# A change to a kernel

A Trainium2 kernel in raw Bass. Each change is traced through the code before it is run; then its result is given, and at the end why.

## The inputs

The reference program's inputs, by name, type and shape:

~~~text
x: float32 [8, 512, 256]
ctx_1024: float32 [8, 1024, 256]
mask_1x1xSxS2_bk1: bool [1, 1, 512, 1024]
L0_xattn_w_q: float32 [256, 1024]
L0_xattn_w_k: float32 [256, 1024]
L0_xattn_w_v: float32 [256, 1024]
L0_xattn_w_o: float32 [1024, 256]
L0_ffn_kernel: float32 [256, 256]
L0_ffn_bias: float32 [256]
L0_ffn_a: float32 [256, 16]
L0_ffn_b: float32 [16, 256]
~~~

## The kernel

This version passes the check below. Parts that the changes do not touch are left out, as marked.

~~~python
import concourse.bass as bass
from concourse import mybir
from contextlib import ExitStack
fp32 = mybir.dt.float32
fp16 = mybir.dt.float16
i32 = mybir.dt.int32
u8 = mybir.dt.uint8
ALU = mybir.AluOpType
ACT = mybir.ActivationFunctionType
AX = mybir.AxisListType
P = 128
EPS = 1e-5
QMAX = 7.0
ROUND = 1.5 * 2.0 ** 23
LOWEST = -3.0e38
MASKED = -1.0e30
WINDOW = 160
REST = WINDOW - P
GROUP = P // REST
WS = 64.0
def xattn_ffn(nc, x, ctx_in, mask, w_q, w_k, w_v, w_o, kern, bias, lora_a, lora_b, out):
    B, S, D = x.shape
    K = ctx_in.shape[1]
    HD = w_q.shape[1]
    DH = 64
    H = HD // DH
    R = lora_a.shape[1]
    ST, KT, DT, HT = S // P, K // P, D // P, HD // P
    NG = H // GROUP
    SCALE = DH ** -0.5
    F_EXP = SCALE / (WS * WS)
# ... lines 32 to 39 left out
    with es:
        def sb(name, shape, dt=fp32):
            return es.enter_context(nc.sbuf_tensor(name, shape, dt))
        def sem(name):
            return es.enter_context(nc.semaphore(name))
        ident = sb("ident", [P, P])
# ... lines 46 to 56 left out
        mask_u8 = sb("mask_u8", [P, ST, K], u8)[:, :, :]
        flag = sb("flag", [P, 1], i32)
        span = sb("span", [P, 20])
        batch_row = sb("batch_row", [P, B, 2])
        key_rows = sb("key_rows", [P, B, 2], i32)
        wait_slot = sb("wait_slot", [P, 1])
        ARENA = 186 * 1024
        arena = sb("arena", [P, ARENA // 4])
        class Layout:
            def __init__(self):
                self.at = 0
            def take(self, shape, dt=fp32):
                n = 1
                for s in shape:
                    n *= s
                words = n if dt in (fp32, i32) else n // 2
                a = arena[:, self.at:self.at + words]
                self.at += words
                assert self.at * 4 <= ARENA, self.at * 4
                if dt != fp32:
                    a = a.bitcast(dt)
                names = [f"a{i}" for i in range(len(shape))]
                if len(shape) == 1:
                    return a
                return a.rearrange(f"p ({' '.join(names)}) -> p {' '.join(names)}",
                                   **{m: s for m, s in zip(names[1:], shape[1:])})
# ... lines 83 to 119 left out
        f_ffn_hi = f.take([DT, D], fp16)
        f_ffn_lo = f.take([DT, D], fp16)
        c_all = f.take([B, 2, D])
        c_in = f.take([2, D])
        x_in = f.take([ST, D])
        xn = f.take([ST, D])
        xT_hi = f.take([DT, S], fp16)
        xT_lo = f.take([DT, S], fp16)
        cT_hi = f.take([DT, 2, WINDOW], fp16)
        cT_lo = f.take([DT, 2, WINDOW], fp16)
        k_pair = f.take([HT, 2, WINDOW], fp16)
        q_pair_hi = f.take([HT, S], fp16)
        q_pair_lo = f.take([HT, S], fp16)
        f_k = [f.take([H, 2, WINDOW], fp16) for _ in range(2)]
# ... lines 134 to 154 left out
        x1 = f.take([D])
# ... lines 156 to 170 left out
        KEEP, REST_KEEP = 11, 12
        ps_a = es.enter_context(nc.psum_tensor("ps_a", [P, 2, 1024], fp32))
        gp_s = ps_a
        ps_b = [es.enter_context(nc.psum_tensor(f"ps_b{i}", [P, 512], fp32)) for i in range(4)]
# ... lines 175 to 232 left out
        gathered = [sem(f"gathered{i}") for i in range(2)]
        c_loaded = sem("c_loaded")
        f_chain = sem("f_chain")
        ln_var_made = sem("ln_var_made")
        ln_rstd_made = sem("ln_rstd_made")
        xn_made = sem("xn_made")
        item_made = sem("item_made")
        item_hi = sem("item_hi")
        item_done = sem("item_done")
        k_moved = sem("k_moved")
        q_moved = [sem(f"q_moved{i}") for i in range(NG)]
        scored = sem("scored")
        max_made = sem("max_made")
        exp_made = sem("exp_made")
        turned = sem("turned")
# ... lines 248 to 259 left out
        ITEMS = []
# ... lines 261 to 273 left out
        NI = len(ITEMS)
        assert NI % 2 == 0
        NU = ST * H
        TAIL = 5
        def item_evacuation(eng, kind, i, j, src, copy, scale_copy):
            if kind == "xT":
                return copy(g_xT[:, i, :], src[:, :])
            if kind == "cT":
                return copy(g_cT[:, i, j * 512:(j + 1) * 512], src[:, :])
            if kind == "q":
                return scale_copy(g_qT[:, i, :], src[:, :])
            if kind == "k":
                return copy(g_kT[:, i, j * 512:(j + 1) * 512], src[:, :])
            n = 512 // DH
            return copy(g_v[:, i, j * n:(j + 1) * n, 0:DH], src[:, :].rearrange("p (h d) -> p h d", h=n))
        NS = ST * NG
        NT = B * ST
        LAST = B * NS
        SLOTS = LAST + 2 * NG
        LANES = 3
        PROJ = [["c", "x0"], ["x1"], ["k0", "k1"], ["k2"],
                ["k3", "v0"], ["v1"], ["r0", "r1"], [],
                ["q0"], ["q1"], ["q2", "q3"], [],
                ["q4", "q5"], ["q6"], ["q7"], []]
        LATE = [[("o0", 1)], [("n", 2), ("o1", 1)], [("f", 2)], [("w", 1)]]
        K_TILES = 2
        ALL_PROJ = [i for slot in PROJ for i in slot]
        AHEAD = "q5"
        SPLIT = ("o0", "o1", "n")
        LOOP_AT, LOOP_END = 2 * NG, 2 * NG + 2 * NS * ((B - 2) // 2)
        def slot_items(k):
            proj = PROJ[k % NS] if k < LAST - NS else []
            late = [(name, k // NG - back) for name, back in LATE[k % NG] if 0 <= k // NG - back < NT]
            return proj, late
        def items_before(k):
            n = hi = len(ALL_PROJ)
            for j in range(k):
                proj, late = slot_items(j)
                n, hi = n + len(proj) + len(late), hi + len(proj) + sum(name in SPLIT for name, _ in late)
            return n, hi
        PAIR_ITEMS, PAIR_HI = [items_before(LOOP_AT + 2 * NS)[i] - items_before(LOOP_AT)[i] for i in range(2)]
        assert all(sum(map(len, slot_items(k))) <= LANES for k in range(SLOTS))
        assert PAIR_ITEMS % LANES == 0
        class Slot:
            def __init__(self, k, turn=None):
                self.k, self.turn = k, turn
                self.u, self.batch, self.par = k % NS, k // NS, k // NS % 2
                self.t, self.g = self.u // NG, self.u % NG
                self.proj, self.late = slot_items(k)
                self.norm_ahead = k < LAST - 2 * NS
            def before(self):
                return Slot(self.k - 1, self.turn)
            def bank(self, i):
                return (items_before(self.k)[0] + i) % LANES
            def per_pair(self, n, first):
                return first if self.turn is None else self.turn * n + first
            def slots(self, each, more=0):
                return self.per_pair(2 * NS * each, self.k * each + more)
            def batches(self, each, more):
                return self.per_pair(2 * each, self.batch * each + more)
            def tiles(self, tile, each, more):
                return self.per_pair(2 * ST * each, tile * each + more)
            def item(self, i, more=0):
                return self.per_pair(PAIR_ITEMS, items_before(self.k)[0] + i + more)
            def hi_item(self, i, more=0):
                return self.per_pair(PAIR_HI, items_before(self.k)[1] + i + more)
        def all_slots(eng, run):
            for k in range(SLOTS):
                run(Slot(k))
        class Start(Slot):
            def __init__(self):
                self.k, self.turn, self.batch, self.par, self.proj = -1, None, -1, 1, ALL_PROJ
            def item(self, i, more=0):
                return i + more
            hi_item = item
            def bank(self, i):
                return i % LANES
        W_ORDER = (1, 2, 0, 3)
        def split_low(eng, i):
            eng.wait_ge(scaled, W_ORDER.index(i) + 1)
            eng.tensor_tensor(w_lo[i], raw_w[i], w_hi[i], ALU.subtract).then_inc(split_lo[i], 1)
        def ffn_max(pool):
            pool.wait_ge(ffn_max_part, 1)
            nc.gpsimd.partition_all_reduce(ffn_scale[:, 1:2], ffn_scale[:, 0:1], P,
                                           bass.bass_isa.ReduceOp.max).then_inc(ffn_max_all, 1)
        def ffn_weights(dve):
            steps = [0]
            def link(ins):
                steps[0] += 1
                ins.then_inc(ffn_steps, 1)
                dve.wait_ge(ffn_steps, steps[0])
# ... lines 365 to 376 left out
        def fast_sp(sp):
            def move_keys(s, done):
                sp.wait_ge(item_done, done)
                dst = f_k[1 - s.par].rearrange("p (m e) i k -> p m e (i k)", e=2)
                src = k_pair.rearrange("p m i k -> p m (i k)")
                for half in range(2):
                    for e in range(2):
                        sp.dma_start(dst[half * DH:(half + 1) * DH, :, e, :],
                                     src[e * DH:(e + 1) * DH, :, :]).then_inc(k_moved, 16)
            def move_queries(s, done, grp):
                sp.wait_ge(item_done, done)
                dst = f_q[1 - s.par].rearrange("p (m e) q -> p m e q", e=2)
                m = slice(GROUP // 2 * grp, GROUP // 2 * (grp + 1))
                for e in range(2):
                    own, other = slice(e * DH, (e + 1) * DH), slice((1 - e) * DH, (2 - e) * DH)
                    sp.dma_start(dst[own, m, e, :], q_pair_hi[own, m, :]).then_inc(q_moved[grp], 16)
                    sp.dma_start(dst[other, m, e, :], q_pair_lo[own, m, :]).then_inc(q_moved[grp], 16)
            s = Start()
            sp.wait_ge(xn_made, ST)
            sp.dma_start(x_in, x_v[1]).then_inc(x_loaded, 16)
            move_keys(s, ALL_PROJ.index("k3") + 1)
            sp.wait_ge(gathered[1], 16 * 2 * (B - 1))
            sp.dma_start(c_in, c_all[:, 1]).then_inc(c_loaded, 16)
            for grp in range(NG):
                move_queries(s, ALL_PROJ.index(f"q{GROUP // 2 * (grp + 1) - 1}") + 1, grp)
            def slot(s):
                if "k3" in s.proj:
                    move_keys(s, s.item(len(s.proj)))
                if s.u == 8 and s.norm_ahead:
                    sp.wait_ge(xn_made, s.batches(ST, 2 * ST))
                    sp.dma_start(x_in, x_v[s.per_pair(2, s.batch + 2)]).then_inc(x_loaded, 16)
                    sp.dma_start(c_in, c_all[:, s.per_pair(2, s.batch + 2)]).then_inc(c_loaded, 16)
                for grp in range(NG):
                    if f"q{GROUP // 2 * (grp + 1) - 1}" in s.proj:
                        move_queries(s, s.item(len(s.proj)), grp)
                tile = s.k // NG
                if s.g == 2 and s.k < LAST:
                    if tile >= 2:
                        sp.wait_ge(t_var_made, s.tiles(tile, 1, -1))
                    sp.dma_start(x_res[:, tile % 2], xt_v[s.tiles(tile, 1, 0)]).then_inc(res_loaded[tile % 2], 16)
                if s.g == 3 and tile >= 2:
                    sp.wait_ge(out_made, s.tiles(tile, 1, -1))
                    sp.dma_start(outt_v[s.tiles(tile, 1, -2)], y[:, tile % 2]).then_inc(out_stored[tile % 2], 16)
            all_slots(sp, slot)
            for i in range(2):
                sp.wait_ge(out_stored[i], 16 * (B * ST // 2 + 1))
        def fast_pool(pool):
            for b in range(B):
                for j in range(2):
                    nc.gpsimd.indirect_dma_start(
                        out=c_in[:, j, :] if b == 0 else c_all[:, b, j, :], out_offset=None, in_=ctx_rows,
                        in_offset=bass.IndirectOffsetOnAxis(ap=key_rows[:, b, j:j + 1], axis=0)) \
                        .then_inc(gathered[min(b, 1)], 16)
            def norm(n):
                pool.wait_ge(ln_var_made, n)
                nc.gpsimd.tensor_tensor(ln_rstd, ln_var, neg_half[:, :], ALU.pow).then_inc(ln_rstd_made, 1)
            split_low(nc.gpsimd, 3)
            norm(2)
            def slot(s):
                if s.g == 0 and s.k >= 2 * NG:
                    tile = s.k // NG - 2
                    pool.wait_ge(t_var_made, s.tiles(tile, 1, 1))
                    nc.gpsimd.tensor_tensor(t_rstd, t_var, neg_half[:, 0:1], ALU.pow).then_inc(t_rstd_made, 1)
                    nc.gpsimd.tensor_tensor(x1b, x1, bias_all[:, :], ALU.add).then_inc(x1b_made, 1)
                if s.u == 11 and s.norm_ahead:
                    norm(s.batches(1, 3))
            all_slots(pool, slot)
        def fast_act(act):
            def item(s, i, name):
                par = 1 - s.par
                kind, j = name[0], int(name[1:] or 0)
                act.wait_ge(item_made, s.item(i, 1))
                bank = p_item[s.bank(i)]
                if kind == "c":
                    src = bank[:, :].rearrange("p (d t k) -> p d t k", d=DT, t=2)
                    nc.scalar.activation(cT_hi[:, :, :, 0:P], src, ACT.Copy)
                    ins = nc.scalar.activation(cT_hi[:, :, 0, P:WINDOW], src[:, :, 1, 0:P:GROUP], ACT.Copy)
                elif kind == "x":
                    ins = nc.scalar.activation(xT_hi[:, j, :], bank[:, :], ACT.Copy)
                elif kind == "k":
                    a, z = K_TILES * j, K_TILES * (j + 1)
                    if j == 0 and s.k >= 0:
                        act.wait_ge(k_moved, s.batches(64, 64))
                    ins = nc.scalar.activation(
                        k_pair[:, a:z, 0, :],
                        bank[:, 0:(z - a) * WINDOW].rearrange("p (m k) -> p m k", m=z - a), ACT.Copy)
                elif kind == "v":
                    n = H // 2
                    ins = nc.scalar.activation(v_hi[par][:, n * j:n * (j + 1), 0:DH],
                                               bank[:, :].rearrange("p (h d) -> p h d", h=n), ACT.Copy,
                                               scale=span[:, KEEP:KEEP + 1])
                elif kind == "r":
                    src = bank[:, :].rearrange("p (g e d) -> p g e d", e=GROUP, d=DH)
                    for e in range(GROUP):
                        ins = nc.scalar.activation(vr_hi[par][:, 2 * j:2 * j + 2, e, 0:DH], src[:, :, e, :],
                                                   ACT.Copy, scale=span[:, REST_KEEP + e:REST_KEEP + e + 1])
                else:
                    if j % 2 == 0 and s.k >= 0:
                        act.wait_ge(q_moved[j // 2], s.batches(64, 64))
                    ins = nc.scalar.activation(q_pair_hi[:, j, :], bank[:, :], ACT.Copy)
                ins.then_inc(item_hi, 1)
            def exps(s):
                act.wait_ge(max_made, s.slots(1, 2))
                for h in range(GROUP):
                    ins = nc.scalar.activation(probs[(s.k + 1) % 2][:, :, h],
                                               p_scores[:, h // 2, h % 2 * WINDOW:(h % 2 + 1) * WINDOW], ACT.Exp,
                                               bias=neg_max[:, 1, h:h + 1], scale=F_EXP)
                ins.then_inc(exp_made, 1)
            def tail_item(s, i, name):
                act.wait_ge(item_made, s.item(i, 1))
                bank = p_item[s.bank(i)]
                if name == "n":
                    ins = nc.scalar.activation(x2T_hi.rearrange("p t q -> p (t q)"), bank[:, 0:D], ACT.Copy)
                else:
                    m = slice(HT // 2 * int(name[1]), HT // 2 * (int(name[1]) + 1))
                    ins = nc.scalar.activation(oT_hi[:, m, :].rearrange("p t q -> p (t q)"), bank[:, :], ACT.Copy)
                ins.then_inc(item_hi, 1)
            s = Start()
            for i, name in enumerate(ALL_PROJ):
                item(s, i, name)
                if name == "k3":
                    act.wait_ge(ffn_made, 1)
                    nc.scalar.activation(f_ffn_hi, ffn_w[:, :, :], ACT.Copy).then_inc(split_hi, 1)
                if name == AHEAD:
                    exps(s)
            def slot(s):
                if s.k < LAST:
                    act.wait_ge(turned, s.slots(1, 1))
                    nc.scalar.activation(pT_hi[s.k % 2].rearrange("p h q -> p (h q)"),
                                         p_trans[:, 0:(GROUP + 1) * P], ACT.Copy).then_inc(pT_hi_made, 1)
                if s.k < LAST - 1:
                    exps(s)
                for i, name in enumerate(s.proj):
                    item(s, i, name)
                for i, (name, _) in enumerate(s.late):
                    if name in SPLIT:
                        tail_item(s, len(s.proj) + i, name)
            all_slots(act, slot)
        def fast_dve(dve):
            links = [0]
            def link(s, ins):
                links[0] += 1
                ins.then_inc(f_chain, 1)
                dve.wait_ge(f_chain, s.per_pair(PAIR_LINKS, links[0]))
            PAIR_LINKS = 2 * (NS * 2 + 2 * ST + 2)
# ... lines 522 to 524 left out
            def norm_stats(s, t, n):
                dve.wait_ge(x_loaded, n)
                ins = nc.vector.bn_stats(ln_stats[:, t, :], x_in[:, t, :])
                if t == ST - 1:
                    link(s, ins)
            def norm_var(s):
                nc.vector.memset(wait_slot[:, :], 0.0)
                for t in range(ST):
                    ins = nc.vector.bn_aggr(ln_mv[:, t, :], ln_stats[:, t, :])
                link(s, ins)
                nc.vector.tensor_scalar(ln_var, ln_mv[:, :, 1], EPS, None, ALU.add).then_inc(ln_var_made, 1)
            def norm_apply(t, n):
                dve.wait_ge(ln_rstd_made, n)
                nc.vector.tensor_scalar(xn[:, t, :], x_in[:, t, :], ln_mv[:, t, 0:1], ln_rstd[:, t:t + 1],
                                        ALU.subtract, ALU.mult).then_inc(xn_made, 1)
            def item(s, i, name):
                par = 1 - s.par
                kind, j = name[0], int(name[1:] or 0)
                dve.wait_ge(item_hi, s.hi_item(i, 1))
                bank = p_item[s.bank(i)]
                if kind == "c":
                    src = bank[:, :].rearrange("p (d t k) -> p d t k", d=DT, t=2)
                    nc.vector.tensor_tensor(cT_lo[:, :, :, 0:P], src, cT_hi[:, :, :, 0:P], ALU.subtract)
                    ins = nc.vector.tensor_tensor(cT_lo[:, :, 0, P:WINDOW], src[:, :, 1, 0:P:GROUP],
                                                  cT_hi[:, :, 0, P:WINDOW], ALU.subtract)
                elif kind == "x":
                    ins = nc.vector.tensor_tensor(xT_lo[:, j, :], bank[:, :], xT_hi[:, j, :], ALU.subtract)
                elif kind == "k":
                    a, z = K_TILES * j, K_TILES * (j + 1)
                    ins = nc.vector.tensor_tensor(
                        k_pair[:, a:z, 1, :],
                        bank[:, 0:(z - a) * WINDOW].rearrange("p (m k) -> p m k", m=z - a),
                        k_pair[:, a:z, 0, :], ALU.subtract)
                elif kind == "v":
                    n = H // 2
                    ins = nc.vector.scalar_tensor_tensor(
                        out=v_lo[par][:, n * j:n * (j + 1), 0:DH], in0=bank[:, :].rearrange("p (h d) -> p h d", h=n),
                        scalar=span[:, KEEP:KEEP + 1], in1=v_hi[par][:, n * j:n * (j + 1), 0:DH], op0=ALU.mult,
                        op1=ALU.subtract)
                elif kind == "r":
                    src = bank[:, :].rearrange("p (g e d) -> p g e d", e=GROUP, d=DH)
                    for e in range(GROUP):
                        ins = nc.vector.scalar_tensor_tensor(
                            out=vr_lo[par][:, 2 * j:2 * j + 2, e, 0:DH], in0=src[:, :, e, :],
                            scalar=span[:, REST_KEEP + e:REST_KEEP + e + 1],
                            in1=vr_hi[par][:, 2 * j:2 * j + 2, e, 0:DH], op0=ALU.mult, op1=ALU.subtract)
                else:
                    ins = nc.vector.tensor_tensor(q_pair_lo[:, j, :], bank[:, :], q_pair_hi[:, j, :], ALU.subtract)
                ins.then_inc(item_done, 1)
            def maxima(s):
                dve.wait_ge(scored, s.slots(1, 2))
                link(s, nc.vector.tensor_reduce(
                    neg_max[:, 0, :].rearrange("p (i e) -> p i e", i=2),
                    p_scores[:, :, 0:2 * WINDOW].rearrange("p i (e k) -> p i e k", e=2), AX.X, ALU.max, negate=True))
                nc.vector.tensor_scalar(neg_max[:, 1, :], neg_max[:, 0, :], F_EXP, None, ALU.mult) \
                    .then_inc(max_made, 1)
            split_low(nc.vector, 1)
            for i, name in enumerate(ALL_PROJ):
                item(start, i, name)
                if name == "k3":
                    ffn_weights(dve)
                    dve.wait_ge(split_hi, 5)
                    nc.vector.tensor_tensor(f_ffn_lo, ffn_w[:, :, :], f_ffn_hi, ALU.subtract).then_inc(ffn_split, 1)
                if name == "v1":
                    for t in range(ST):
                        norm_stats(start, t, 32)
                    norm_var(start)
                if name == "q1":
                    for t in range(ST):
                        norm_apply(t, 2)
                if name == "q2":
                    for par in range(2):
                        nc.vector.memset(v_lo[par][:, :, DH], 0.0)
                        nc.vector.memset(vr_lo[par][:, :, :, DH], 0.0)
                        nc.vector.tensor_scalar(v_hi[par][:, :, DH], ones_h[:, 0:H], span[:, KEEP:KEEP + 1], None, ALU.mult)
                        for e in range(GROUP):
# ... lines 601 to 605 left out
            def tail_item(s, i, name, tile):
                bank = p_item[s.bank(i)]
                if name in SPLIT:
                    split_before = sum(other in SPLIT for other, _ in s.late[:i - len(s.proj)])
                    dve.wait_ge(item_hi, s.hi_item(len(s.proj) + split_before, 1))
                else:
                    dve.wait_ge(item_made, s.item(i, 1))
                if name[0] == "o":
                    m = slice(HT // 2 * int(name[1]), HT // 2 * (int(name[1]) + 1))
                    nc.vector.tensor_tensor(oT_lo[:, m, :].rearrange("p t q -> p (t q)"), bank[:, :],
                                            oT_hi[:, m, :].rearrange("p t q -> p (t q)"), ALU.subtract) \
                        .then_inc(item_done, 1)
                elif name == "n":
                    nc.vector.tensor_tensor(x2T_lo.rearrange("p t q -> p (t q)"), bank[:, 0:D],
                                            x2T_hi.rearrange("p t q -> p (t q)"), ALU.subtract).then_inc(item_done, 1)
                elif name == "w":
                    dve.wait_ge(res_loaded[tile % 2], s.per_pair(16 * ST, 16 * (tile // 2 + 1)))
                    nc.vector.scalar_tensor_tensor(out=x1, in0=bank[:, 0:D], scalar=1.0 / (WS * WS),
                                                   in1=x_res[:, tile % 2], op0=ALU.mult, op1=ALU.add) \
                        .then_inc(item_done, 1)
                    dve.wait_ge(item_done, s.item(i, 1))
                    link(s, nc.vector.bn_stats(t_stats, x1))
                    nc.vector.memset(wait_slot[:, :], 0.0)
                    link(s, nc.vector.bn_aggr(t_mv, t_stats))
                    nc.vector.tensor_scalar(t_var, t_mv[:, 1:2], EPS, None, ALU.add).then_inc(t_var_made, 1)
                else:
                    dve.wait_ge(x1b_made, s.tiles(tile, 1, 1))
# ... lines 633 to 636 left out
            def slot(s):
                for name, tile in s.late:
                    if name == "n":
                        dve.wait_ge(t_rstd_made, s.tiles(tile, 1, 1))
                        nc.vector.tensor_scalar(x2, x1, t_mv[:, 0:1], t_rstd, ALU.subtract, ALU.mult) \
                            .then_inc(x2_made, 1)
                if 2 <= s.k <= LAST + 1:
                    k = s.k - 2
                    out_bank = p_out[:, 0:GROUP * (DH + 1)].rearrange("p (h d) -> p h d", h=GROUP)
                    dve.wait_ge(pv_made, s.slots(1, -1))
                    link(s, nc.vector.reciprocal(inv_sum[k % 2], out_bank[:, :, DH]))
                    nc.vector.tensor_tensor(
                        attn[k // NG % 2][:, k % NG * GROUP * DH:(k % NG + 1) * GROUP * DH]
                        .rearrange("p (h d) -> p h d", h=GROUP),
                        out_bank[:, :, 0:DH], inv_sum[k % 2].unsqueeze(2).broadcast_to([P, GROUP, DH]), ALU.mult) \
                        .then_inc(attn_made, 1)
                b = s.before()
                first = 1
                if s.k >= 1:
                    for i, name in enumerate(b.proj[:first]):
                        item(b, i, name)
                if s.k < LAST - 1:
                    maxima(s)
                if s.k >= 1:
                    for i, name in enumerate(b.proj[first:]):
                        item(b, first + i, name)
                    for i, (name, tile) in enumerate(b.late):
                        tail_item(b, len(b.proj) + i, name, tile)
                if s.k < LAST:
                    dve.wait_ge(pT_hi_made, s.slots(1, 1))
                    nc.vector.tensor_tensor(pT_lo[s.k % 2].rearrange("p h q -> p (h q)"),
                                            p_trans[:, 0:(GROUP + 1) * P],
                                            pT_hi[s.k % 2].rearrange("p h q -> p (h q)"), ALU.subtract) \
                        .then_inc(pT_lo_made, 1)
                if s.norm_ahead and s.u in (9, 10):
                    for t in range(ST // 2 * (s.u - 9), ST // 2 * (s.u - 8)):
                        norm_stats(s, t, s.batches(16, 16 * 3))
                if s.norm_ahead and s.u == 11:
                    norm_var(s)
                if s.norm_ahead and s.u >= NS - ST:
                    norm_apply(s.u - (NS - ST), s.batches(1, 3))
            all_slots(dve, slot)
        def fast_pe(pe):
            def wt(i, half):
                return (w_hi, w_lo)[half][i].rearrange("p (t n) -> p t n", t=HT if i == 3 else DT)
            def halves(dst, terms, first=True, last=True):
                n = 3 * len(terms)
                for j, (a_hi, a_lo, b_hi, b_lo) in enumerate(terms):
                    for i, (a, c) in enumerate(((a_hi, b_hi), (a_hi, b_lo), (a_lo, b_hi))):
                        at = 3 * j + i
                        mm = nc.tensor.matmul(dst, a, c, start=(first and at == 0), stop=(last and at == n - 1))
                return mm
            def claim(s, i):
                if s.k >= 0 or i >= LANES:
                    pe.wait_ge(item_done, s.item(i, 1 - LANES))
                return p_item[s.bank(i)]
            def item(s, i, name):
                kind, j = name[0], int(name[1:] or 0)
                bank = claim(s, i)
                if kind == "c":
                    if s.k < 0:
                        pe.wait_ge(gathered[0], 16 * 2)
                    else:
                        pe.wait_ge(c_loaded, s.batches(16, 16))
                    for d in range(DT):
                        for part in range(2):
                            mm = nc.tensor.transpose(bank[:, (2 * d + part) * P:(2 * d + part + 1) * P],
                                                     c_in[:, part, d * P:(d + 1) * P], ident[:, :])
                elif kind == "x":
                    pe.wait_ge(xn_made, s.batches(ST, 2 * ST))
                    for t in range(ST):
                        mm = nc.tensor.transpose(bank[:, t * P:(t + 1) * P], xn[:, t, j * P:(j + 1) * P], ident[:, :])
                elif kind == "k":
                    a, z = K_TILES * j, K_TILES * (j + 1)
                    for m in range(a, z):
                        cols = slice(m * P, (m + 1) * P)
                        mm = halves(bank[:, (m - a) * WINDOW:(m - a + 1) * WINDOW],
                                    [(wt(1, 0)[:, d, cols], wt(1, 1)[:, d, cols], cT_hi[:, d, 0, :],
                                      cT_lo[:, d, 0, :]) for d in range(DT)])
                elif kind == "q":
                    cols = slice(j * P, (j + 1) * P)
                    mm = halves(bank[:, :], [(wt(0, 0)[:, d, cols], wt(0, 1)[:, d, cols], xT_hi[:, d, :],
                                              xT_lo[:, d, :]) for d in range(DT)])
                else:
                    part = 0 if kind == "v" else 1
                    cols = slice(j * 512, (j + 1) * 512)
                    mm = halves(bank[:, :], [(cT_hi[:, d, part, 0:P], cT_lo[:, d, part, 0:P], wt(2, 0)[:, d, cols],
                                              wt(2, 1)[:, d, cols]) for d in range(DT)])
                mm.then_inc(item_made, 1)
            def scores(s):
                k = s.k + 1
                par, t, grp = k // NS % 2, k % NS // NG, k % NG
                if t == 0:
                    pe.wait_ge(q_moved[grp], s.per_pair(128, 64 * (k // NS + 1)))
                    if grp == 0:
                        pe.wait_ge(k_moved, s.per_pair(128, 64 * (k // NS + 1)))
                for i in range(2):
                    for e in range(2):
                        h = grp * GROUP + 2 * i + e
                        for half in range(2):
                            mm = nc.tensor.matmul(p_scores[:, i, e * WINDOW:(e + 1) * WINDOW],
                                                  f_q[par][:, h, t * P:(t + 1) * P], f_k[par][:, h, half, :],
                                                  start=(half == 0), stop=(half == 1))
                mm.then_inc(scored, 1)
            start = Start()
            for i, name in enumerate(ALL_PROJ):
                if name in ("k0", "v0", "q0"):
                    pe.wait_ge(split_lo[{"k0": 1, "v0": 2, "q0": 0}[name]], 1)
                item(start, i, name)
                if name == AHEAD:
                    scores(start)
            pe.wait_ge(keep_made, 1)
            pe.wait_ge(split_lo[3], 1)
            pe.wait_ge(ffn_split, 1)
            def tail_item(s, i, name, tile):
                bank = claim(s, i)
                if name[0] == "o":
                    pe.wait_ge(attn_made, s.slots(1, -2 if name == "o0" else -1))
                    for m in range(HT // 2):
                        c = int(name[1]) * HT // 2 + m
                        mm = nc.tensor.transpose(bank[:, m * P:(m + 1) * P],
                                                 attn[tile % 2][:, c * P:(c + 1) * P], ident[:, :])
                elif name == "w":
                    between = slot_items(s.k - 1)
                    pe.wait_ge(item_done, s.item(0, -len(between[0] + between[1])))
                    mm = halves(bank[:, 0:D], [(oT_hi[:, m, :], oT_lo[:, m, :], wt(3, 0)[:, m, :],
                                                wt(3, 1)[:, m, :]) for m in range(HT)])
# ... lines 764 to 767 left out
                else:
                    after = len(slot_items(s.k - 1)[1]) - 1
                    pe.wait_ge(item_done, s.item(0, -after))
                    mm = halves(bank[:, 0:D], [(x2T_hi[:, d, :], x2T_lo[:, d, :], f_ffn_hi[:, d, :],
                                                f_ffn_lo[:, d, :]) for d in range(DT)])
                mm.then_inc(item_made, 1)
            def slot(s):
                if s.k < LAST:
                    pe.wait_ge(exp_made, s.slots(1, 1))
                if s.k < LAST - 1:
                    scores(s)
                if s.k < LAST:
                    if s.k >= 1:
                        pe.wait_ge(pT_lo_made, s.slots(1, 0))
                    pr = probs[s.k % 2]
                    for h in range(GROUP):
                        nc.tensor.transpose(p_trans[:, h * P:(h + 1) * P], pr[:, 0:P, h], ident[:, :])
                    nc.tensor.transpose(p_trans[:, GROUP * P:(GROUP + 1) * P],
                                        pr[:, P:WINDOW, :].rearrange("p k e -> p (k e)"), ident[:, :]) \
                        .then_inc(turned, 1)
                if 1 <= s.k <= LAST:
                    k = s.k - 1
                    par, grp = k // NS % 2, k % NG
                    hi, lo, dst = pT_hi[k % 2], pT_lo[k % 2], p_out
                    cols = DH + 1
                    if s.k == LAST:
                        pe.wait_ge(pT_lo_made, LAST)
                    if s.k >= 2:
                        pe.wait_ge(attn_made, s.slots(1, -1))
                    halves(dst[:, 0:GROUP * cols],
                           [(hi[:, GROUP, :], lo[:, GROUP, :], vr_hi[par][:, grp].rearrange("p e d -> p (e d)"),
                             vr_lo[par][:, grp].rearrange("p e d -> p (e d)"))], last=False)
                    for e in range(GROUP):
                        h = grp * GROUP + e
                        mm = halves(dst[:, e * cols:(e + 1) * cols],
                                    [(hi[:, e, :], lo[:, e, :], v_hi[par][:, h, :], v_lo[par][:, h, :])],
                                    first=False, last=(e == GROUP - 1))
                    mm.then_inc(pv_made, 1)
                for i, name in enumerate(s.proj):
                    item(s, i, name)
                for i, (name, tile) in enumerate(s.late):
                    tail_item(s, len(s.proj) + i, name, tile)
            all_slots(pe, slot)
        def after_setup(eng):
            for i in range(4):
                eng.wait_ge(raw_loaded[i], 16)
            eng.wait_ge(scaled, 4)
            eng.wait_ge(split_lo[0], 1)
            eng.wait_ge(split_lo[2], 1)
            eng.wait_ge(ffn_made, 1)
            eng.wait_ge(xn_made, ST)
        def general_sp(sp):
            after_setup(sp)
# ... lines 821 to 829 left out
            for i in range(2):
                sp.wait_ge(y_stored[i], 16 * (B * ST // 2 + 1))
        def general_pool(pool):
            after_setup(pool)
            nc.gpsimd.memset(g_v[:, :, :, DH:DH + 1], 1.0).then_inc(g_ones, 1)
            with pool.Fori(0, B) as b:
                pool.wait_ge(g_var, b * (ST + 1) + 1)
                nc.gpsimd.tensor_tensor(rstd[:, :], var_eps[:, :], neg_half[:, :], ALU.pow).then_inc(g_rstd, 1)
                for t in range(ST):
                    pool.wait_ge(g_var, b * (ST + 1) + (t + 2))
                    nc.gpsimd.tensor_tensor(rstd[:, 0:1], var_eps[:, 0:1], neg_half[:, 0:1],
                                            ALU.pow).then_inc(g_rstd, 1)
                    pool.wait_ge(g_x1_made, b * ST + (t + 1))
                    nc.gpsimd.tensor_tensor(g_x1b[:, :], g_x1[:, :], bias_all[:, :], ALU.add).then_inc(g_x1b_made, 1)
        def general_act(act):
            after_setup(act)
            act.sem_inc(y_stored[0], 16)
            act.sem_inc(y_stored[1], 16)
            with act.Fori(0, B) as b:
# ... lines 849 to 855 left out
                for u in range(NU):
# ... lines 857 to 860 left out
                    nc.scalar.activation(g_pT[:, KT // 2:KT, :].rearrange("p t q -> p (t q)"), gp_t[1][:, :],
                                         ACT.Copy).then_inc(g_pT_act, 1)
        def general_dve(dve):
            ffn_weights(dve)
# ... lines 865 to 867 left out
            dve.wait_ge(g_setup, 1)
            nc.vector.tensor_scalar(g_mask, g_mask, MASKED, None, ALU.mult).then_inc(g_setup, 1)
            dve.wait_ge(g_setup, 2)
            nc.vector.tensor_reduce(g_nan, g_mask, AX.X, ALU.max).then_inc(g_setup, 1)
# ... lines 872 to 874 left out
            LINKS = ST + 1 + NU + ST * 2
            with dve.Fori(0, B) as b:
                chain[0] = 0
                base = b * LINKS
                def link(ins, apart=False):
                    chain[0] += 1
                    ins.then_inc(g_dve, 1)
                    dve.wait_ge(g_dve, base + chain[0])
                    if apart:
                        nc.vector.memset(wait_slot[:, :], 0.0)
# ... lines 885 to 890 left out
                link(ins)
                nc.vector.tensor_scalar(var_eps[:, :], mean_var[:, :, 1], EPS, None, ALU.add).then_inc(g_var, 1)
                dve.wait_ge(g_rstd, b * (ST + 1) + 1)
                for t in range(ST):
# ... lines 895 to 902 left out
                def mask_scores(u):
                    t = u // H
                    dve.wait_ge(g_scores, b * NU + (u + 1))
                    dve.wait_ge(g_probs, b * NU + (u + 1))
                    nc.vector.memset(wait_slot[:, :], 0.0)
                    link(nc.vector.tensor_tensor_reduce(
                        out=g_s[:, :], in0=gp_s[:, u % 2, :], in1=g_mask[:, t, :], scale=1.0, scalar=LOWEST,
                        op0=ALU.add, op1=ALU.max, accum_out=g_max[:, 0:1]))
                    nc.vector.tensor_scalar(g_max[:, 1:2], g_max[:, 0:1], -1.0, None, ALU.mult).then_inc(g_masked, 1)
                def norm_heads(u):
                    h = u % H
                    dve.wait_ge(g_pv, b * NU + (u + 1))
                    dve.wait_ge(g_o_made, b * NU + (u + 1))
                    nc.vector.reciprocal(g_inv[:, :], gp_o[:, DH:DH + 1]).then_inc(g_inv_made, 1)
                    dve.wait_ge(g_inv_made, b * NU + (u + 1))
                    nc.vector.tensor_scalar(g_o[:, h * DH:(h + 1) * DH], gp_o[:, 0:DH], g_inv[:, :],
                                            g_nan[:, u // H:u // H + 1], ALU.mult, ALU.add).then_inc(g_o_made, 1)
# ... lines 920 to 997 left out
                def scores(u):
                    t, h = u // H, u % H
                    lo = DH * (h % 2)
                    for c in range(K // 512):
                        mm = nc.tensor.matmul(gp_s[:, u % 2, c * 512:(c + 1) * 512],
                                              g_qT[lo:lo + DH, h // 2, t * P:(t + 1) * P],
                                              g_kT[lo:lo + DH, h // 2, c * 512:(c + 1) * 512], start=True, stop=True)
                    mm.then_inc(g_scores, 1)
# ... lines 1006 to 1052 left out
        def path(eng, fast, general):
            eng.wait_ge(setup_done, 1)
            with eng.If(eng.value_load(flag[0:1, 0:1], min_val=0, max_val=1)):
                fast(eng)
            with eng.Else():
                general(eng)
        @block.sync
        def _(sp):
            sp.dma_start(mask_u8[:, :, :], mask_v).then_inc(mask_loaded, 16)
            sp.dma_start(x_in, x_v[0]).then_inc(x_loaded, 16)
            for i in W_ORDER:
                sp.dma_start(raw_w[i].rearrange("p (t n) -> p t n", t=HT if i == 3 else DT),
                             (w_q, w_k, w_v, w_o)[i].rearrange("(t p) n -> p t n", p=P)).then_inc(raw_loaded[i], 16)
            path(sp, fast_sp, general_sp)
# ... lines 1067 to 1108 left out
            def link(ins):
                steps[0] += 1
                ins.then_inc(setup_dve, 1)
                dve.wait_ge(setup_dve, steps[0])
# ... lines 1113 to 1127 left out
            def col(i):
                return span[:, i:i + 1]
# ... lines 1130 to 1196 left out
_INS = ['x', 'ctx_1024', 'mask_1x1xSxS2_bk1', 'L0_xattn_w_q', 'L0_xattn_w_k', 'L0_xattn_w_v', 'L0_xattn_w_o',
        'L0_ffn_kernel', 'L0_ffn_bias', 'L0_ffn_a', 'L0_ffn_b']
_OUTS = [((8, 512, 256), 'float32')]
def kernel(**inputs):
# ... lines 1201 to 1206 left out
    for name in _INS:
        a = _np.ascontiguousarray(inputs[name])
        arrays[f"in_{name}_dram"] = a
        args.append(nc.dram_tensor(f"in_{name}_dram", a.shape, _mybir.dt.from_np(a.dtype), kind="ExternalInput").ap())
    for i, (shape, dtype) in enumerate(_OUTS):
        dt = _mybir.dt.from_np(_np.dtype(dtype))
        args.append(nc.dram_tensor(f"out_{i}_dram", shape, dt, kind="ExternalOutput").ap())
# ... lines 1214 to 1218 left out
~~~

## The check

Each version is built for the chip and then run in the instruction-level simulator with its race detector on. The run must end, and the outputs must be finite and agree with the reference within bounds. A version can fail by a data race, a semaphore race, a deadlock, NaN or inf, wrong values, a read of memory that it has not written, or a refusal by the build. The simulator fills memory that was never written with NaN and refuses most reads of bytes that still belong to an earlier tile.

## Change 1, to the kernel above

~~~diff
--- before.py
+++ after.py
@@ -60,7 +60,7 @@
         batch_row = sb("batch_row", [P, B, 2])
         key_rows = sb("key_rows", [P, B, 2], i32)
         wait_slot = sb("wait_slot", [P, 1])
-        ARENA = 186 * 1024
+        ARENA = 190 * 1024
         arena = sb("arena", [P, ARENA // 4])
         class Layout:
             def __init__(self):
@@ -123,8 +123,8 @@
         c_in = f.take([2, D])
         x_in = f.take([ST, D])
         xn = f.take([ST, D])
-        xT_hi = f.take([DT, S], fp16)
-        xT_lo = f.take([DT, S], fp16)
+        x_split = f.take([2, ST * D], fp16)
+        xT = f.take([2, ST, DT, P], fp16)
         cT_hi = f.take([DT, 2, WINDOW], fp16)
         cT_lo = f.take([DT, 2, WINDOW], fp16)
         k_pair = f.take([HT, 2, WINDOW], fp16)
@@ -236,6 +236,9 @@
         ln_var_made = sem("ln_var_made")
         ln_rstd_made = sem("ln_rstd_made")
         xn_made = sem("xn_made")
+        xn_hi = sem("xn_hi")
+        xn_split = sem("xn_split")
+        xT_loaded = sem("xT_loaded")
         item_made = sem("item_made")
         item_hi = sem("item_hi")
         item_done = sem("item_done")
@@ -291,7 +294,7 @@
         LAST = B * NS
         SLOTS = LAST + 2 * NG
         LANES = 3
-        PROJ = [["c", "x0"], ["x1"], ["k0", "k1"], ["k2"],
+        PROJ = [["c"], [], ["k0", "k1"], ["k2"],
                 ["k3", "v0"], ["v1"], ["r0", "r1"], [],
                 ["q0"], ["q1"], ["q2", "q3"], [],
                 ["q4", "q5"], ["q6"], ["q7"], []]
@@ -313,7 +316,6 @@
             return n, hi
         PAIR_ITEMS, PAIR_HI = [items_before(LOOP_AT + 2 * NS)[i] - items_before(LOOP_AT)[i] for i in range(2)]
         assert all(sum(map(len, slot_items(k))) <= LANES for k in range(SLOTS))
-        assert PAIR_ITEMS % LANES == 0
         class Slot:
             def __init__(self, k, turn=None):
                 self.k, self.turn = k, turn
@@ -391,15 +393,25 @@
                     own, other = slice(e * DH, (e + 1) * DH), slice((1 - e) * DH, (2 - e) * DH)
                     sp.dma_start(dst[own, m, e, :], q_pair_hi[own, m, :]).then_inc(q_moved[grp], 16)
                     sp.dma_start(dst[other, m, e, :], q_pair_lo[own, m, :]).then_inc(q_moved[grp], 16)
+            def turn_queries(split, used):
+                sp.wait_ge(xn_split, split)
+                if used is not None:
+                    sp.wait_ge(item_made, used)
+                sp.dma_start_transpose(xT.rearrange("p i t d q -> p (i t d) q"),
+                                       x_split.rearrange("p i n -> p (i n)")).then_inc(xT_loaded, 16)
             s = Start()
             sp.wait_ge(xn_made, ST)
             sp.dma_start(x_in, x_v[1]).then_inc(x_loaded, 16)
+            turn_queries(1, None)
             move_keys(s, ALL_PROJ.index("k3") + 1)
             sp.wait_ge(gathered[1], 16 * 2 * (B - 1))
             sp.dma_start(c_in, c_all[:, 1]).then_inc(c_loaded, 16)
             for grp in range(NG):
                 move_queries(s, ALL_PROJ.index(f"q{GROUP // 2 * (grp + 1) - 1}") + 1, grp)
             def slot(s):
+                if s.u == 0 and s.proj:
+                    last = s.before()
+                    turn_queries(s.batches(1, 2), s.item(0) if s.k else len(ALL_PROJ))
                 if "k3" in s.proj:
                     move_keys(s, s.item(len(s.proj)))
                 if s.u == 8 and s.norm_ahead:
@@ -421,7 +433,17 @@
             for i in range(2):
                 sp.wait_ge(out_stored[i], 16 * (B * ST // 2 + 1))
         def fast_pool(pool):
+            def split_queries(made, turned):
+                pool.wait_ge(xn_made, made)
+                if turned is not None:
+                    pool.wait_ge(xT_loaded, turned)
+                rows = xn.rearrange("p t d -> p (t d)")
+                nc.gpsimd.tensor_copy(x_split[:, 0, :], rows).then_inc(xn_hi, 1)
+                pool.wait_ge(xn_hi, made // ST if isinstance(made, int) else made)
+                nc.gpsimd.tensor_tensor(x_split[:, 1, :], rows, x_split[:, 0, :], ALU.subtract).then_inc(xn_split, 1)
             for b in range(B):
+                if b == 1:
+                    split_queries(ST, None)
                 for j in range(2):
                     nc.gpsimd.indirect_dma_start(
                         out=c_in[:, j, :] if b == 0 else c_all[:, b, j, :], out_offset=None, in_=ctx_rows,
@@ -432,6 +454,7 @@
                 nc.gpsimd.tensor_tensor(ln_rstd, ln_var, neg_half[:, :], ALU.pow).then_inc(ln_rstd_made, 1)
             split_low(nc.gpsimd, 3)
             norm(2)
+            split_queries(2 * ST, 16)
             def slot(s):
                 if s.g == 0 and s.k >= 2 * NG:
                     tile = s.k // NG - 2
@@ -440,6 +463,14 @@
                     nc.gpsimd.tensor_tensor(x1b, x1, bias_all[:, :], ALU.add).then_inc(x1b_made, 1)
                 if s.u == 11 and s.norm_ahead:
                     norm(s.batches(1, 3))
+                if s.u == NS - 1 and s.norm_ahead:
+                    split_next(s)
+            def split_next(s):
+                rows = xn.rearrange("p t d -> p (t d)")
+                pool.wait_ge(xn_made, s.batches(ST, 3 * ST))
+                nc.gpsimd.tensor_copy(x_split[:, 0, :], rows).then_inc(xn_hi, 1)
+                pool.wait_ge(xn_hi, s.batches(1, 3))
+                nc.gpsimd.tensor_tensor(x_split[:, 1, :], rows, x_split[:, 0, :], ALU.subtract).then_inc(xn_split, 1)
             all_slots(pool, slot)
         def fast_act(act):
             def item(s, i, name):
@@ -451,8 +482,6 @@
                     src = bank[:, :].rearrange("p (d t k) -> p d t k", d=DT, t=2)
                     nc.scalar.activation(cT_hi[:, :, :, 0:P], src, ACT.Copy)
                     ins = nc.scalar.activation(cT_hi[:, :, 0, P:WINDOW], src[:, :, 1, 0:P:GROUP], ACT.Copy)
-                elif kind == "x":
-                    ins = nc.scalar.activation(xT_hi[:, j, :], bank[:, :], ACT.Copy)
                 elif kind == "k":
                     a, z = K_TILES * j, K_TILES * (j + 1)
                     if j == 0 and s.k >= 0:
@@ -533,7 +562,9 @@
                     ins = nc.vector.bn_aggr(ln_mv[:, t, :], ln_stats[:, t, :])
                 link(s, ins)
                 nc.vector.tensor_scalar(ln_var, ln_mv[:, :, 1], EPS, None, ALU.add).then_inc(ln_var_made, 1)
-            def norm_apply(t, n):
+            def norm_apply(t, n, split):
+                if t == 0:
+                    dve.wait_ge(xn_split, split)
                 dve.wait_ge(ln_rstd_made, n)
                 nc.vector.tensor_scalar(xn[:, t, :], x_in[:, t, :], ln_mv[:, t, 0:1], ln_rstd[:, t:t + 1],
                                         ALU.subtract, ALU.mult).then_inc(xn_made, 1)
@@ -547,8 +578,6 @@
                     nc.vector.tensor_tensor(cT_lo[:, :, :, 0:P], src, cT_hi[:, :, :, 0:P], ALU.subtract)
                     ins = nc.vector.tensor_tensor(cT_lo[:, :, 0, P:WINDOW], src[:, :, 1, 0:P:GROUP],
                                                   cT_hi[:, :, 0, P:WINDOW], ALU.subtract)
-                elif kind == "x":
-                    ins = nc.vector.tensor_tensor(xT_lo[:, j, :], bank[:, :], xT_hi[:, j, :], ALU.subtract)
                 elif kind == "k":
                     a, z = K_TILES * j, K_TILES * (j + 1)
                     ins = nc.vector.tensor_tensor(
@@ -591,7 +620,7 @@
                     norm_var(start)
                 if name == "q1":
                     for t in range(ST):
-                        norm_apply(t, 2)
+                        norm_apply(t, 2, 1)
                 if name == "q2":
                     for par in range(2):
                         nc.vector.memset(v_lo[par][:, :, DH], 0.0)
@@ -674,7 +703,7 @@
                 if s.norm_ahead and s.u == 11:
                     norm_var(s)
                 if s.norm_ahead and s.u >= NS - ST:
-                    norm_apply(s.u - (NS - ST), s.batches(1, 3))
+                    norm_apply(s.u - (NS - ST), s.batches(1, 3), s.batches(1, 2))
             all_slots(dve, slot)
         def fast_pe(pe):
             def wt(i, half):
@@ -702,10 +731,6 @@
                         for part in range(2):
                             mm = nc.tensor.transpose(bank[:, (2 * d + part) * P:(2 * d + part + 1) * P],
                                                      c_in[:, part, d * P:(d + 1) * P], ident[:, :])
-                elif kind == "x":
-                    pe.wait_ge(xn_made, s.batches(ST, 2 * ST))
-                    for t in range(ST):
-                        mm = nc.tensor.transpose(bank[:, t * P:(t + 1) * P], xn[:, t, j * P:(j + 1) * P], ident[:, :])
                 elif kind == "k":
                     a, z = K_TILES * j, K_TILES * (j + 1)
                     for m in range(a, z):
@@ -715,8 +740,11 @@
                                       cT_lo[:, d, 0, :]) for d in range(DT)])
                 elif kind == "q":
                     cols = slice(j * P, (j + 1) * P)
-                    mm = halves(bank[:, :], [(wt(0, 0)[:, d, cols], wt(0, 1)[:, d, cols], xT_hi[:, d, :],
-                                              xT_lo[:, d, :]) for d in range(DT)])
+                    if j == 0:
+                        pe.wait_ge(xT_loaded, s.batches(16, 32))
+                    mm = halves(bank[:, :].rearrange("p (t q) -> p t q", t=ST),
+                                [(wt(0, 0)[:, d, cols], wt(0, 1)[:, d, cols], xT[:, 0, :, d, :],
+                                  xT[:, 1, :, d, :]) for d in range(DT)])
                 else:
                     part = 0 if kind == "v" else 1
                     cols = slice(j * 512, (j + 1) * 512)
~~~

### Trace

1. The diff in order.
- `ARENA` goes from 186 to 190 KiB.
- `xT_hi`, `xT_lo` become `x_split` [2, ST*D] and `xT` [2, ST, DT, P], both fp16.
- Semaphores `xn_hi`, `xn_split`, `xT_loaded` are added.
- `PROJ` loses `x0` and `x1`; the assert on `PAIR_ITEMS` goes.
- SP gains `turn_queries`, a DMA transpose, in Start and at u == 0.
- Pool gains `split_queries` and `split_next`.
- ACT and DVE lose kind "x".
- `norm_apply` gains a wait on `xn_split`.
- PE loses kind "x"; "q" reads `xT` after a wait on `xT_loaded`.

2. Space. With S = 512, D = 256, ST = 4 and DT = 2, the old pair took 2·(2·512·2) = 4096 bytes. `x_split` is 2·1024·2 = 4096 and `xT` is 2·4·2·128·2 = 4096. Growth is 4096 bytes, and the arena grows by 4·1024 = 4096. The arena assert therefore holds as before. The whole SBUF total cannot be formed, since several allocations are in left-out lines.

3. Is the transpose legal and correctly indexed? It is issued from SP, fp16, SBUF to SBUF, with 128 partitions. The Trainium skill's DMA page asks for HWDGE, 2-byte data, an SBUF destination and a partition count that is a multiple of 16; all hold. The source column is i·1024 + t·256 + d·128 + p, so the 128-column block is i·8 + t·2 + d. The destination is `p (i t d) q`, the same block number. "q" then reads `xT[:, 0, :, d, :]`, [128, 4, 128], into a bank viewed as [128, 4, 128], which is 512 fp32 columns in one bank. The layout agrees. All transposes come from one engine, so there is no second transpose stream.

4. Do the values of `xn_split` and `xT_loaded` match?
- Start: Pool waits `xn_made` 4, copies, waits `xn_hi` 1, subtracts, and `xn_split` is 1. SP transposes, and `xT_loaded` is 16. PE q0 waits `batches(16, 32)` with batch -1, which is 16.
- DVE at q1 waits `xn_split` 1, writes xn, and `xn_made` reaches 8. Pool then waits 8 and `xT_loaded` 16, and `xn_split` becomes 2.
- Slot 0: SP waits `xn_split` 2 and `item_made` 17, and `xT_loaded` becomes 32. Slot 8's q0 waits 32.
- Batch 0, u = 12: DVE waits `xn_split` 2. At u = 15 Pool waits `xn_made` 12 and `xn_hi` 3, and `xn_split` becomes 3. Slot 16 waits 3.
- Last: `norm_ahead` covers batches 0 to 5, giving `xn_split` 8. Batch 6 waits 6 + 2 = 8, then q0 waits 96 + 32 = 128 = 8 transposes · 16.
The counts close.

5. `split_next` has no `xT_loaded` wait. Can it overwrite `x_split` while the transpose reads it? In batch 0 the transpose is issued at slot 0. PE's q0 at slot 8 waits `xT_loaded` 32; ACT waits that item's `item_made`, DVE waits its `item_hi` in slot 9, and only afterwards does DVE run `norm_apply` at u = 12 to 15. Pool's `pool.wait_ge(xn_made, s.batches(ST, 3 * ST))` waits for those. The chain orders the overwrite after the read.

6. Could `xT` be overwritten while PE reads it? The transpose waits `item_made` at `s.item(0)`, the count of all items before the slot, which includes the previous q7. That closes it.

7. Can the new waits close a cycle? In Start, Pool issues the batch 0 gathers and then waits on `xn_made` 4, which the passing SP Start also waits on, and on its own `xn_hi` 1. SP's transpose needs Pool's split only. Pool's second split needs DVE after q1; of the new waits, q1 needs the first transpose only. At slot 16 SP needs earlier PE items, whose inputs (`c_in` loaded in Start, residual tiles, moved q) were issued by SP in Start or in earlier slots. No cycle appears.

8. Item numbering. `ALL_PROJ` is now c, k0, k1, k2, k3, v0, v1, r0, r1, q0 to q7: 17 names instead of 19. `bank` takes `items_before(k)[0] + i` modulo 3, and PE and DVE walk the items in the same order. `all_slots` passes `Slot(k)` with `turn=None`, so `PAIR_ITEMS` is never used and the removed assert guards nothing here.

9. Which waits did the removed items carry? "c" writes cT: ACT writes `cT_hi`, then DVE writes `cT_lo` and runs `ins.then_inc(item_done, 1)`. The first reader is k0 on PE, through `cT_hi[:, d, 0, :]` and `cT_lo[:, d, 0, :]`. The "k" branch on PE has no wait of its own. The only generic one is in `claim`: `if s.k >= 0 or i >= LANES: pe.wait_ge(item_done, s.item(i, 1 - LANES))`.
Before the change, Start's order was c = 0, x0 = 1, x1 = 2, k0 = 3. k0 waited `item_done` ≥ 3 + 1 - 3 = 1, which is item c finished. The bank claim doubled as the data wait.

10. After the change k0 has i = 1 and k1 has i = 2, with s.k = -1. The condition `s.k >= 0 or i >= LANES` is false for both, so neither waits. The first `item_done` wait is k2's, with i = 3, value 1. What else precedes k0 on PE? `pe.wait_ge(split_lo[...["k0": 1]], 1)`, that is `split_lo[1]`. It is incremented by `split_low(nc.vector, 1)`, which DVE runs before its `for i, name in enumerate(ALL_PROJ)` loop, hence before c's subtraction. It says nothing of ACT's write of `cT_hi` either: ACT waits `item_made` 1 for c, which PE posts just before k0. So k0's matmuls may read both halves while ACT and DVE are still writing them. The omitted lines of `fast_pe` are inside `tail_item`, after this loop, and cannot add the wait.

11. Is the same gap present in the slots? At slot 0 c is item 17 and slot 1 is empty; k0 at slot 2 is item 18 and its claim waits `item_done` ≥ 16, which excludes c. However, PE at slot 2 has first waited `pT_lo_made` 2, which DVE posts at the end of slot 1, after `item(b, i, name)` for c. That closes slot 2. At slot 18 four items (o0, n, o1 and k0 itself) follow c, so k0's claim covers it. The gap is confined to Start.

12. The added DVE and Pool neighbours: `tensor_tensor` on Pool reads `x_split[:, 0, :]` only after `xn_hi`, and touches no PSUM. No fault there.

13. Forecast. The transpose path and its semaphores hold. The removal of x0 and x1 takes away the spacing that made k0's claim wait for item c. On every schedule PE reads `cT_hi` and `cT_lo` for k0 and k1 with nothing ordering ACT's and DVE's writes before them. The expected first report is a race on these SBUF bytes. If the unwritten contents were noticed first, it would show as a read of unwritten memory or NaN, which ranks second.

Verdict before the run: it fails with a data race (chance of passing: 4 in 100).

### Result

The version read memory that it had not written, or went out of bounds.

~~~text
RuntimeError: Attempt to read data for sbuf tensor arena (id: 24) accessed memory that's uninitialized
~~~

## Trying a fix

Steps 9 and 10 found it. k0 and k1 are items 1 and 2 of Start, so `claim` waits for nothing, and the matmuls read `cT_hi` and `cT_lo` in the arena unwritten. The message names `arena` (id 24). A repair supplies `item_done` 1 before k0.

~~~diff
--- before.py
+++ after.py
@@ -769,4 +769,6 @@
             start = Start()
             for i, name in enumerate(ALL_PROJ):
+                if name == "k0":
+                    pe.wait_ge(item_done, 1)
                 if name in ("k0", "v0", "q0"):
                     pe.wait_ge(split_lo[{"k0": 1, "v0": 2, "q0": 0}[name]], 1)
~~~

`item_done` 1 is posted by DVE's last write of `cT_lo`, which follows ACT's `item_hi` for c, so both halves are written before k0, and k1 follows on PE. Item c needs nothing from k0, so no cycle forms; no count or byte changes. Slots 2 and 18 are already ordered, as step 11 found. What remains is the transpose path, never reached in a completed run: its block order in the simulator is the main risk. Chance of passing: 77 in 100.

The patched version passed the check.

The run confirms that the added wait suffices: with k0 held until item c is finished, the check passes, the transpose path and its semaphores included (not run on a chip). The patch cures the fault and keeps the whole change. The wait also holds k0's first matmul, which reads only `cT_hi`; the second reads `cT_lo`, whose last write posts `item_done`. No other printed place needs mending; slots 2 and 18 are ordered already.

## Why change 1 failed

The rule: a wait that frees a bank orders a reader behind its producer only while enough items stand between the two. In the passing kernel k0 had i = 3 in Start, so its claim on the bank also waited for c. The change removed `x0` and `x1`, and with them that cover.

A chip would be harmed too (not run): the Trainium skill's big-picture page says engines run in parallel and synchronize only through semaphores, so k0 and k1 could multiply whatever SBUF held.

The trace in hindsight. Steps 9 and 10 reached the missing wait with the right counts, and the patched version passed with only that wait added. Step 13 went wrong in naming the report: "The expected first report is a race on these SBUF bytes", with unwritten memory ranked second. It named the unwritten contents but took for granted that the race detector would speak before the read itself was refused.

The printed code speaks for the unwritten read, though lines that set up the arena are left out: `cT_hi = f.take([DT, 2, WINDOW], fp16)` only reserves space, and the printed writers of `cT_hi` and `cT_lo` are the two "c" branches, first run in Start. Between its own `mm.then_inc(item_made, 1)` for c, the post on which ACT has yet to act, and k0, PE waits only on `split_lo[1]`. The check's text says never-written memory is filled with NaN and lists such a read as a failure. A missing wait before the very first write thus reads unwritten bytes when the reader runs first; a missing wait before a later rewrite could have read old, written data.

Step 11's recount holds: slot 2 is closed by `pT_lo_made`, and slot 18 by k0's own claim.

To carry over. When items are removed from a rotating-bank pipeline, recount whether each remaining consumer's bank claim, or another wait before it, still covers its producer, prologue included where early claims skip the wait. If the uncovered read runs before anything has written the buffer's bytes, forecast a read of unwritten memory ahead of a race.
